# A change to a kernel

A Trainium2 kernel in Tile for eight cores. Each change is traced through the code before it is run; then its result is given, and at the end why.

## The inputs

From the reference program:

~~~python
kernel_name = 'mk_adj_ffn_d2_adj_r2_f5fae4'
~~~

The reference program's inputs, by name, type and shape, before any split over the cores:

~~~text
x: bfloat16 [1354, 256]
adj: bfloat16 [1354, 1354]
L0_gnn_W: bfloat16 [256]
L0_ffn_ln1_g: bfloat16 [256]
L0_ffn_ln1_b: bfloat16 [256]
L0_ffn_ln2_g: bfloat16 [256]
L0_ffn_ln2_b: bfloat16 [256]
L0_ffn_wq: bfloat16 [256, 256]
L0_ffn_bq: bfloat16 [256]
L0_ffn_wk: bfloat16 [256, 256]
L0_ffn_bk: bfloat16 [256]
L0_ffn_wv: bfloat16 [256, 256]
L0_ffn_bv: bfloat16 [256]
L0_ffn_wo: bfloat16 [256, 256]
L0_ffn_bo: bfloat16 [256]
L0_ffn_router_w: bfloat16 [256, 8]
L0_ffn_router_b: bfloat16 [8]
L0_ffn_w1: bfloat16 [8, 256, 1024]
L0_ffn_b1: bfloat16 [8, 1024]
L0_ffn_w2: bfloat16 [8, 1024, 256]
L0_ffn_b2: bfloat16 [8, 256]
L1_gnn_W: bfloat16 [256, 256]
L1_gnn_attn_l: bfloat16 [256, 1]
L1_gnn_attn_r: bfloat16 [256, 1]
L1_ffn_Wg: bfloat16 [256, 8]
L1_ffn_bg: bfloat16 [8]
L1_ffn_W1: bfloat16 [8, 256, 1024]
L1_ffn_b1: bfloat16 [8, 1024]
L1_ffn_W2: bfloat16 [8, 1024, 256]
L1_ffn_b2: bfloat16 [8, 256]
~~~

## The kernel

This version passes the check below. Parts that the changes do not touch are left out, as marked.

~~~python
import numpy as np
import concourse.bass as bass
from concourse import mybir
AF = mybir.ActivationFunctionType
ALU = mybir.AluOpType
AX = mybir.AxisListType
BF = mybir.dt.bfloat16
F16 = mybir.dt.float16
F32 = mybir.dt.float32
N = 1354
T = 170
H = 85
R8 = 8
NP = T * R8
D = 256
E = 8
FF = 1024
CAP = 271
GROUPS = [list(range(8))]
def input_shard_spec():
    ax = ("core_a", "core_b", "hbm")
    return {
        "L0_ffn_wq": (None, ax),
        "L0_ffn_wk": (None, ax),
        "L0_ffn_wv": (None, ax),
        "L0_ffn_bq": (ax,),
        "L0_ffn_bk": (ax,),
    }
def kernel(tc, ins, outs):
    nc = tc.nc
    out = outs[0]
    V, S, G, PE, SY = nc.vector, nc.scalar, nc.gpsimd, nc.tensor, nc.sync
    pools = [tc.sbuf_pool(name="sb", bufs=1), tc.psum_pool(name="ps", bufs=1)]
    sb = pools[0].__enter__()
    pp = pools[1].__enter__()
    mbufs, cbufs = [3], [2]
    def st(shape, dt, name):
        return sb.tile(shape, dt, name=name)
    def pm(shape, dt=F32):
        return pp.tile(shape, dt, name="m", tag="m", bufs=mbufs[0])
    def pc(shape, dt=F32):
        return pp.tile(shape, dt, name="c", tag="c", bufs=cbufs[0])
    def sync_dep(a, b):
        tc.add_manual_dep(a.ins, b.ins.name,
                          mybir.DependencyInfo(mybir.DependencyClass.Sync, mybir.DependencyReason.DATA),
                          reason="order")
    CT, CI, CL = 128, 213, 597
    CW = CL + 8
# ... lines 49 to 57 left out
    def dims(q, *ds):
        ds = list(ds) + [(c_one[q], c_one[q])] * 4
        return ds[:4]
# ... lines 61 to 63 left out
    off6 = nc.s_assert_within(SY.snap(pid * T + 164 - ((pid + 1) // 8) * 6), 0, 1348,
                              skip_runtime_bounds_check_because="164 + 170 * pid, and 1348 for the last core")
    def load_rows(dst, src):
        a = SY.dma_start(out=dst[:, 0, :], in_=src[bass.ds(base, H), :])
        SY.dma_start(out=dst[0:79, 1, :], in_=src[bass.ds(base + H, 79), :])
        SY.dma_start(out=dst[79:85, 1, :], in_=src[bass.ds(off6, 6), :])
    xo = st([H, 2, D], BF, "xo")
    load_rows(xo, ins["x"])
    ad = sb.tile([H, 2, NP], BF, name="ad", tag="big2", bufs=1)
# ... lines 73 to 77 left out
    S.dma_start(out=gw0[:], in_=ins["L0_gnn_W"][:].unsqueeze(0).to_broadcast([H, D]))
    cst = st([128, CW], F16, "cst")
    S.dma_start(out=cst[:], in_=cst_d[:])
# ... lines 81 to 83 left out
    idb = st([128, 128], BF, "idb")
    S.activation(idb[:], ident, AF.Copy)
    iob = st([H, T], BF, "iob")
    ltr = st([128, H], F16, "ltr")
    def col2(name, src):
        t = st([128, 2], BF, name)
        S.dma_start(out=t[:], in_=src.rearrange("(k p) -> p k", p=128))
        return t, st([128, 2], F32, name + "f")
    g1c_, g1c = col2("g1c", ins["L0_ffn_ln1_g"][:])
    b1c_, b1c = col2("b1c", ins["L0_ffn_ln1_b"][:])
# ... lines 94 to 117 left out
    rb0 = st([1, 8], BF, "rb0")
    rw1 = st([128, 2, 8], BF, "rw1")
    rb1 = st([1, 8], BF, "rb1")
    eb1 = st([64, 128], BF, "eb1")
    eb2 = st([8, D], BF, "eb2")
    fb1 = st([64, 128], BF, "fb1")
    fb2 = st([8, D], BF, "fb2")
    gW = st([128, 2, D], BF, "gW")
    alb = st([128, D], BF, "alb")
    arb = st([128, D], BF, "arb")
    SY.dma_start(out=gW[:], in_=ins["L1_gnn_W"].rearrange("(k p) n -> p k n", p=128))
    SY.dma_start(out=alb[:], in_=ins["L1_gnn_attn_l"].rearrange("n o -> (n o)").unsqueeze(0).to_broadcast([128, D]))
    SY.dma_start(out=arb[:], in_=ins["L1_gnn_attn_r"].rearrange("n o -> (n o)").unsqueeze(0).to_broadcast([128, D]))
    g2r = st([H, D], BF, "g2r")
    b2r = st([H, D], BF, "b2r")
    def late_loads():
        return [
            (g2c_[:], ins["L0_ffn_ln2_g"][:].rearrange("(k p) -> p k", p=128)),
            (b2c_[:], ins["L0_ffn_ln2_b"][:].rearrange("(k p) -> p k", p=128)),
            (g2r[:], ins["L0_ffn_ln2_g"][:].unsqueeze(0).to_broadcast([H, D])),
            (b2r[:], ins["L0_ffn_ln2_b"][:].unsqueeze(0).to_broadcast([H, D])),
            (rw0[:], ins["L0_ffn_router_w"].rearrange("(k p) n -> p k n", p=128)),
            (rb0[:], ins["L0_ffn_router_b"][:].unsqueeze(0)),
            (eb1[:], ins["L0_ffn_b1"].rearrange("e (f p) -> (e f) p", p=128)),
            (eb2[:], ins["L0_ffn_b2"][:]),
            (rw1[:], ins["L1_ffn_Wg"].rearrange("(k p) n -> p k n", p=128)),
            (rb1[:], ins["L1_ffn_bg"][:].unsqueeze(0)),
            (fb1[:], ins["L1_ffn_b1"].rearrange("e (f p) -> (e f) p", p=128)),
            (fb2[:], ins["L1_ffn_b2"][:]),
        ]
    ones16 = st([1, 128], F16, "ones16")
    V.memset(ones16[:], 1.0)
    onesf = st([128, 8], F32, "onesf")
    V.memset(onesf[:], 1.0)
    onesq = st([128, 128], F16, "onesq")
    V.memset(onesq[:], 1.0)
    mhalf = st([128, 4], F32, "mhalf")
    V.memset(mhalf[:], -0.5)
    warm = st([1, 4], F32, "warm")
    V.memset(warm[:], 1.0)
    G.tensor_tensor(out=warm[:], in0=warm[:], in1=mhalf[0:1], op=ALU.pow)
    def table(fn, after):
        sync_dep(S.activation(warm[:], mhalf[0:1], fn), after)
    pool_later = []
    def late_pool(i):
        pool_later.append(i)
        return i
    w1 = [[sb.tile([128, 2, FF], BF, name=f"w1_0_{e}", tag=f"wsh{e}", bufs=1) for e in range(E)],
          [st([128, 2, FF], BF, f"w1_1_{e}") for e in range(E)]]
    w2 = [[st([128, 8, D], BF, f"w2_0_{e}") for e in range(E)], [None] * E]
    wnames = [("L0_ffn_w1", "L0_ffn_w2"), ("L1_ffn_W1", "L1_ffn_W2")]
    chain = []
    def weight_dma(dst, src, after=None):
        d = SY.dma_start(out=dst, in_=src)
        if after is not None and len(chain) < 3:
            sync_dep(d, after)
        if len(chain) >= 3:
            sync_dep(d, chain[-3])
        chain.append(d)
        return d
    def load_w1(l, e, after=None):
        src = ins[wnames[l][0]][e].rearrange("(k p) f -> p k f", p=128)
        for k in range(2):
            weight_dma(w1[l][e][:, k], src[:, k], after)
    def load_w2(l, e, after=None):
        src = ins[wnames[l][1]][e].rearrange("(f p) d -> p f d", p=128)
        for k in range(2):
            weight_dma(w2[l][e][:, 4 * k:4 * k + 4], src[:, 4 * k:4 * k + 4], after)
    def ln_stats(src, tag, eps=1e-5):
        mv = st([H, 2, 2], F32, "mv" + tag)
        for h in range(2):
            bs = st([H, 6], F32, f"bs{tag}{h}")
            V.bn_stats(bs[:], src[:, h, :])
            V.bn_aggr(mv[:, h, :], bs[:])
        rs = st([H, 2], F32, "rs" + tag)
        G.tensor_scalar(out=rs[:], in0=mv[:, :, 1], scalar1=eps, scalar2=None, op0=ALU.add)
        G.tensor_tensor(out=rs[:], in0=rs[:], in1=mhalf[0:H, 0:2], op=ALU.pow)
        return mv, rs
    def ln_half(src, tag, eps=1e-5):
        mv = st([H, 2], F32, "mv" + tag)
        bs = st([H, 6], F32, "bs" + tag)
        V.bn_stats(bs[:], src)
        V.bn_aggr(mv[:], bs[:])
        rs = st([H, 1], F32, "rs" + tag)
        V.tensor_scalar(out=rs[:], in0=mv[:, 1:2], scalar1=eps, scalar2=None, op0=ALU.add)
        G.tensor_tensor(out=rs[:], in0=rs[:], in1=mhalf[0:H, 0:1], op=ALU.pow)
        return mv, rs
    def norm_half(dst, src, mv, rs):
        return V.tensor_scalar(out=dst, in0=src, scalar1=mv[:, 0:1], scalar2=rs[:], op0=ALU.subtract, op1=ALU.mult)
    def normalize(dst, src, mv, rs):
        for h in range(2):
            i_ = V.tensor_scalar(out=dst[:, h, :], in0=src[:, h, :], scalar1=mv[:, h, 0:1], scalar2=rs[:, h:h + 1],
                                 op0=ALU.subtract, op1=ALU.mult)
        return i_
    zt_last = []
    def to_cols(z, tag, gc=None, bc=None):
# ... lines 214 to 218 left out
        if gc is None:
            V.tensor_copy(zt[:].rearrange("p k (h f) -> p k h f", h=2),
                          p[:, :, 0:256].rearrange("p k (h f) -> p k h f", h=2)[:, :, :, 0:H])
        else:
            for k in range(2):
                zt_last[:] = [V.tensor_scalar(out=zt[:, k, :].rearrange("p (h f) -> p h f", h=2),
# ... lines 225 to 229 left out
    war = st([128, 2, 2, 128], F16, "war")
    def gnn_prep(after, after2):
        junks = []
        sync_dep(G.tensor_copy(wax[:, :, 0:D], gW[:]), after)
        for k in range(2):
            junk = sb.tile([128, 4, T], F32, name="hb", tag="hb", bufs=2)[:].rearrange("p a b -> p (a b)")[:, 0:2 * D]
# ... lines 236 to 245 left out
    qa = sb.tile([128, NP], F16, name="qa", tag="qa", bufs=1)
    ka = sb.tile([128, 1408], F16, name="ka", tag="ka", bufs=1)
# ... lines 248 to 257 left out
    ET = mybir.EngineType
    lnx = []
    with tc.manual_schedule(engines={ET.DVE, ET.Pool}):
# ... lines 261 to 266 left out
    xall = sb.tile([H, R8, 2, D], F16, name="xall", tag="gat", bufs=1)
# ... lines 268 to 270 left out
    adjT = st([H, 16, T], BF, "adjT")
    for g in range(4):
        p = pp.tile([128, 4, 256], BF, name="m", tag="m", bufs=mbufs[0])
# ... lines 274 to 281 left out
        else:
            sync_dep(V.tensor_copy(a_dst, a_src), xwi[1])
    def warm_up(n, after):
        for _ in range(n):
            p = pm([128, 2, 512])
            sync_dep(PE.matmul(p[:, 0, :], onesq[:], cst[:, 0:512], start=True, stop=True), after)
    for _ in range(2):
        p = pc([128, 512])
        sync_dep(PE.matmul(p[:], onesq[:], cst[:, 0:512], start=True, stop=True), last_tr)
    x1 = sb.tile([H, 2, D], F32, name="x1", tag="r0", bufs=1)
# ... lines 292 to 294 left out
        for jt in range(16):
# ... lines 296 to 303 left out
    EPS = 1e-5
    sync_dep(S.activation(g1c[:], g1c_[:], AF.Copy, scale=float((1.0 + EPS) ** -0.5)), xwi[1])
    sync_dep(S.activation(b1c[:], b1c_[:], AF.Copy), xwi[1])
    z1 = sb.tile([H, 2, D], F16, name="z1", tag="zz", bufs=1)
# ... lines 308 to 310 left out
    with tc.manual_schedule(engines={ET.DVE, ET.Pool}):
# ... lines 312 to 326 left out
    hall = sb.tile([128, 2, NP], F16, name="hall", tag="big", bufs=1)
# ... lines 328 to 338 left out
    sync_dep(V.tensor_tensor(out=boe[:], in0=pb[:], in1=bor[:], op=ALU.add), zt1)
    warm_up(7, zt1)
    rr1 = st([H, 2], F32, "rr1")
    hres = sb.tile([H, 2, D], F32, name="hres", tag="r1", bufs=1)
    for h in range(2):
        sync_dep(G.tensor_scalar(out=rr1[:, h:h + 1], in0=mv1[h][:, 1:2], scalar1=EPS, scalar2=None, op0=ALU.add), zt1)
    G.tensor_tensor(out=rr1[:], in0=rr1[:], in1=mhalf[0:H, 0:2], op=ALU.pow)
# ... lines 346 to 351 left out
    first_qk = None
    def project(w_, p, cs):
        for k in range(2):
            m = PE.matmul(p, w_[:, k, :], hall[:, k, cs:cs + 340], start=k == 0, stop=k == 1)
        return m
# ... lines 357 to 371 left out
    def late_q(c):
        p = pa_.tile([128, 512], F32, name="st", tag="st", bufs=3)
        cs = 680 + c * 340
        project(wq2, p[:, 0:340], cs)
        S.activation(qa[:, cs:cs + 340], p[:, 0:340], AF.Identity, bias=bqs[:], scale=float(sc))
    def values():
        pv = pa_.tile([128, 512], F32, name="st", tag="st", bufs=3)[:, 0:352].rearrange("p (t d) -> p t d", d=32)
        for t in range(11):
            n = 128 if t < 10 else 74
            for k in range(2):
                PE.matmul(pv[0:n, t, :], hall[:, k, t * 128:t * 128 + n], wv[:, k, :], start=k == 0, stop=k == 1)
        S.activation(va[:, 0:10, 0:32], pv[:, 0:10, :], AF.Copy)
        S.activation(va[0:74, 10, 0:32], pv[0:74, 10, :], AF.Copy)
# ... lines 385 to 393 left out
    NQ = [128] * 10 + [80]
    GK = [range(0, 4), range(4, 8), range(8, 11)]
    ACC = [range(0, 3), range(3, 6), range(6, 9), range(9, 11)]
    mx = st([128, 11, 2], F32, "mx")
    mx16 = st([128, 11], F16, "mx16")
    ctxs = sb.tile([32, 2, 680], F16, name="ctxs", tag="big2", bufs=1)
# ... lines 400 to 402 left out
    def unit(t, u):
        n = NQ[t]
        p = pa_.tile([128, 2, 512], F32, name="sm", tag="sm", bufs=2)
        for i in range(2):
            PE.matmul(p[0:n, i, 0:340], qa[:, t * 128:t * 128 + n], ka[:, (2 * u + i) * 340:(2 * u + i + 1) * 340],
                      start=True, stop=True)
        if t < 2 and len(reds) > 1:
            g = pa_.tile([128, 512], F32, name="st", tag="st", bufs=3)
            sync_dep(PE.matmul(g[:, 0:256], hall[:, 0, 0:128], hall[:, 1, 0:256], start=True, stop=True), reds[-2])
        reds.append(V.reduce_max(mx[0:n, t, u:u + 1], p[0:n, :, 0:340], axis=AX.XY))
        for f in ([t] if u == 1 and t in (0, 10) else [t - 1] if u == 0 and t > 1 else []):
            V.tensor_tensor(out=mx16[0:NQ[f], f:f + 1], in0=mx[0:NQ[f], f, 0:1], in1=mx[0:NQ[f], f, 1:2], op=ALU.max)
    def row(t):
        n = NQ[t]
        p = pa_.tile([128, 512], F32, name="st", tag="st", bufs=3)
        PE.matmul(p[0:80, 0:n], mx16[0:n, t:t + 1].to_broadcast([n, 80]), ident[0:n, 0:n], start=True, stop=True)
        S.activation(qa[32:33, t * 128:t * 128 + n], p[32:33, 0:n], AF.Copy, scale=-1.0)
    def sim(t, g):
        n, ks = NQ[t], GK[g]
        p = pa_.tile([128, 4, 128], F32, name="st", tag="st", bufs=3)
        for i, kt in enumerate(ks):
            PE.matmul(p[:, i, 0:n], ka[:, kt * 128:kt * 128 + 128], qa[:, t * 128:t * 128 + n], start=True, stop=True)
        pts[t, g] = sb.tile([128, 4, 128], F16, name="pt", tag="pt", bufs=8)
        S.activation(pts[t, g][:, 0:len(ks), 0:n], p[:, 0:len(ks), 0:n], AF.Exp)
    def pvm(t, g):
# ... lines 428 to 430 left out
        if j == 0 and g == 0:
            accs[a] = pa_.tile([128, 3, 40], F32, name="acc", tag="acc", bufs=1)
# ... lines 433 to 436 left out
        if t == ACC[a][-1] and g == 2:
            rc = sb.tile([128, 3, 1], F32, name="rc", tag="rc", bufs=2)
# ... lines 439 to 442 left out
    def turn(a):
        p = pa_.tile([128, 512], F32, name="st", tag="st", bufs=3)
        PE.matmul(p[:, 0:128], cn[a % 2][:].rearrange("p j d -> p (j d)"), ident, start=True, stop=True)
        for j, t in enumerate(ACC[a]):
            f = ctxs[:].rearrange("p h n -> p (h n)")[:, t * 128:t * 128 + NQ[t]]
            if a == 3 and j == 0:
                V.tensor_copy(f, p[32 * j:32 * j + 32, 0:NQ[t]])
            else:
                last_ctx[:] = [S.activation(f, p[32 * j:32 * j + 32, 0:NQ[t]], AF.Copy)]
    LAT, COL = 130, 0.51
# ... lines 453 to 473 left out
        now, _, kind = min(cand)
# ... lines 475 to 519 left out
    def send_ctx():
        with tc.collective(replica_groups=GROUPS, shared_outs=[ctxg[:]], sems=1) as cc:
            inc = 0
            for h in range(2):
                cs = ctxs[:, h, :].rearrange("p (s f) -> p s f", s=8)
                inc += cc.remote_dma_broadcast_einops(ctxg[:, h], cs, remote_sem=cc.sems[0],
                                                      rearrange="R (p g) S f -> S (R p) g f", sizes={"g": 2})
            cc.wait_inc(cc.sems[0], inc, acquire=[ctxg[:]])
    with tc.manual_schedule(engines={ET.PE, ET.Activation, ET.DVE}):
# ... lines 529 to 532 left out
    sync_dep(S.activation(b2c[:], b2c_[:], AF.Copy), last_ctx[0])
    gnn_prep(first_qk, last_ctx[0])
    pools[1].__exit__(None, None, None)
    pools[1] = tc.psum_pool(name="pb", bufs=1, reuse_waits="tile")
    pp = pools[1].__enter__()
    mbufs[0], cbufs[0] = 1, 6
    xr = sb.tile([H, 2, D], F32, name="xr", tag="xr", bufs=1)
    h2 = st([128, 2, D], F16, "h2")
    sync_dep(G.memset(h2[64:128], 0.0), first_qk)
    z2 = sb.tile([H, 2, D], F16, name="z2", tag="zz", bufs=1)
    pat = [pc([H, D]) for _ in range(2)]
    for h in range(2):
        sync_dep(PE.matmul(pat[h][:], ones16[:, 0:H], boe[:], start=True, stop=False), last_ctx[0])
    send_ctx()
    h2T = st([128, 2, T], F16, "h2T")
    perm = sb.tile([128, 8, 2, T], BF, name="perm", tag="big2", bufs=1)
    mk0 = st([H, 2, 8], F16, "mk0")
    top0 = st([H, 2, 8], F32, "top0")
    with tc.manual_schedule(engines={ET.DVE, ET.Pool}):
        ln2 = []
        for h in range(2):
            for g in range(2):
                PE.matmul(pat[h][:], ctxg[:, h, g, :], wog[:, g, :], start=False, stop=g == 1)
            V.tensor_tensor(out=xa[:, h, :], in0=pat[h][:], in1=hres[:, h, :], op=ALU.add)
        for h in range(2):
            ln2.append(ln_half(xa[:, h, :], f"2{h}"))
        for h in range(2):
            zi = norm_half(z2[:, h, :], xa[:, h, :], *ln2[h])
            ps = [pc([128, H], F16) for _ in range(2)]
            for k in range(2):
                PE.transpose(ps[k][:], z2[:, h, k * 128:(k + 1) * 128], ident[0:H, 0:H])
            S.activation(h2T[:, 1, h * H:(h + 1) * H], ps[1][:], AF.Identity, bias=b2c[:, 1:2], scale=g2c[:, 1:2])
            V.tensor_scalar(out=h2T[:, 0, h * H:(h + 1) * H], in0=ps[0][:], scalar1=g2c[:, 0:1], scalar2=b2c[:, 0:1],
                            op0=ALU.mult, op1=ALU.add)
        for h in range(2):
            p = pc([H, 8])
            for k in range(2):
                PE.matmul(p[:], h2T[:, k, h * H:(h + 1) * H], rw0[:, k, :], start=k == 0, stop=False)
            PE.matmul(p[:], ones16[:, 0:H], rb0[:], start=False, stop=True)
            V.max(top0[:, h, :], p[:])
            V.tensor_scalar(out=mk0[:, h, :], in0=p[:], scalar1=top0[:, h, 1:2], scalar2=None, op0=ALU.is_ge)
        pcn = pc([16, 8])
        for h in range(2):
            PE.matmul(pcn[:], onesq[0:H, 0:16], mk0[:, h, :], start=h == 0, stop=h == 1)
# ... lines 577 to 580 left out
        for h in range(2):
            V.tensor_tensor(out=h2[0:H, h], in0=z2[:, h], in1=g2r[:], op=ALU.mult)
            V.tensor_tensor(out=h2[0:H, h], in0=h2[0:H, h], in1=b2r[:], op=ALU.add)
        G.tensor_tensor(out=xr[:], in0=x1[:], in1=xa[:], op=ALU.add)
    cal = st([128, 8], F16, "cal")
    with tc.collective(replica_groups=GROUPS, shared_outs=[cal[:]], sems=1) as cc:
        inc = cc.remote_dma_broadcast_einops(cal[:], cnt[:], remote_sem=cc.sems[0], repeat="R p e -> S (R p) e")
        cc.wait_inc(cc.sems[0], inc, acquire=[cal[:]])
    mki = st([H, 2, 8], F32, "mki")
    V.tensor_tensor(out=mki[:], in0=mk0[:], in1=iota[:, 0:8].unsqueeze(1).to_broadcast([H, 2, 8]), op=ALU.mult)
    pcu = [pc([H, 8]) for _ in range(2)]
    PE.matmul(pcu[0][:], tri_, mk0[:, 0, :], start=True, stop=False)
    PE.matmul(pcu[1][:], onesq[0:H, 0:H], mk0[:, 0, :], start=True, stop=False)
    PE.matmul(pcu[1][:], tri_, mk0[:, 1, :], start=False, stop=False)
    for h in range(2):
        PE.matmul(pcu[h][:], ltr[:], cal[:], start=False, stop=True)
    for h in range(2):
        V.scalar_tensor_tensor(out=scr[:, h, 0:8], in0=pcu[h][:], scalar=CAP + 0.5, in1=mki[:, h, :],
                               op0=ALU.is_lt, op1=ALU.mult)
    best = st([H, 2], F32, "best")
    V.reduce_max(best[:], scr[:], axis=AX.X)
    oh = st([H, 2, 8], F16, "oh")
    V.tensor_tensor(out=oh[:], in0=scr[:, :, 0:8], in1=best[:].unsqueeze(2).to_broadcast([H, 2, 8]), op=ALU.is_equal)
    def router(hT, rw, rb, tag):
        lg = st([H, 2, 8], F32, "lg" + tag)
        top = st([H, 2, 8], F32, "top" + tag)
        p = pc([H, 2, 8])
        for h in range(2):
            for k in range(2):
                PE.matmul(p[:, h, :], hT[:, k, h * H:(h + 1) * H], rw[:, k, :], start=k == 0, stop=False)
            PE.matmul(p[:, h, :], ones16[:, 0:H], rb[:], start=False, stop=True)
        mk = st([H, 2, 8], F16, "mk" + tag)
        for h in range(2):
            V.max(top[:, h, :], p[:, h, :])
            V.tensor_scalar(out=mk[:, h, :], in0=p[:, h, :], scalar1=top[:, h, 1:2], scalar2=None, op0=ALU.is_ge)
        V.tensor_copy(lg[:], p[:])
        return lg, top, mk
    WHY = "counts of at most 170 tokens and their running sums"
    ysc = [st([128, 2, T], F16, f"ysc{i}") for i in range(2)]
    for i in range(2):
        sync_dep(G.memset(ysc[i][:], 0.0), first_qk)
    def sparse_moe(l, z, mk, choices, wsel, act, b1r, b2r_, res, dst, after_first):
        tg = str(l)
        nst = 2 if l == 0 else 3
        tot = 128 * nst
        pq = pc([128, 8])
        for h in range(2):
            PE.matmul(pq[:], onesq[0:H, :], mk[:, h, :], start=h == 0, stop=h == 1)
        pu = pc([H, 2, 8])
        PE.matmul(pu[:, 0, :], tri_, mk[:, 0, :], start=True, stop=True)
        PE.matmul(pu[:, 1, :], onesq[0:H, 0:H], mk[:, 0, :], start=True, stop=False)
        PE.matmul(pu[:, 1, :], tri_, mk[:, 1, :], start=False, stop=True)
        off = st([128, 8], F32, "off" + tg)
        inc = st([128, 8], F32, "inc" + tg)
# ... lines 635 to 638 left out
        def onehot(e):
            for h in range(2):
                V.tensor_scalar(out=perm[0:H, e, h, :], in0=iob[:], scalar1=rk[:, h, e:e + 1], scalar2=None,
                                op0=ALU.is_equal)
        with tc.manual_schedule(engines={ET.DVE}):
            V.tensor_scalar(out=ci[:], in0=pq[0:1, :], scalar1=1.0, scalar2=None, op0=ALU.max)
            V.tensor_tensor(out=rk[:], in0=pu[:], in1=mk[:], op=ALU.mult)
            V.tensor_copy(ct[:], pq[:])
            onehot(0)
            V.tensor_tensor_scan(out=inc[:], data0=onesf[:], data1=ct[:], initial=0.0, op0=ALU.mult, op1=ALU.add)
            onehot(1)
            V.tensor_tensor(out=off[:], in0=inc[:], in1=ct[:], op=ALU.subtract)
            onehot(2)
            V.tensor_copy(co[:], off[0:1])
            for e in range(3, 6):
                onehot(e)
        _, vn = nc.values_load_multi_w_load_instructions(ci[0:1, 0:8], engines=[ET.PE, ET.Activation, ET.DVE],
                                                         min_val=1, max_val=T, skip_runtime_bounds_check_because=WHY)
        _, vo = nc.values_load_multi_w_load_instructions(co[0:1, 0:8], engines=[ET.Pool, ET.DVE],
                                                         min_val=0, max_val=340, skip_runtime_bounds_check_because=WHY)
        srp = [PE.shape_register(8 * l + e) for e in range(8)]
# ... lines 660 to 669 left out
        def dyn(i):
            for m_ in moves:
                if m_.ins.engine == i.ins.engine:
                    tc.add_manual_dep(i.ins, m_.ins.name,
                                      mybir.DependencyInfo(mybir.DependencyClass.NoSync, mybir.DependencyReason.DATA),
                                      reason="shape")
            return i
        pb_ = pc([128, 64], BF)
        PE.transpose(pb_[:], b1r[:], idb[0:64, 0:64])
        b1c_ = st([128, 8, 8], F32, "b1c" + tg)
        S.activation(b1c_[:].rearrange("p e f -> p (e f)"), pb_[:], AF.Copy)
        xs = sb.tile([128, 8, 2, T], BF, name="xs" + tg, tag="big", bufs=1)
        def gather(e):
            if e >= 6:
                onehot(e)
            p = pc([128, 2, T])
            for k in range(2):
                for h in range(2):
                    dyn(PE.matmul(p[:, k, 0:T].shape_from_register(srp[e]), z[:, h, k * 128:(k + 1) * 128],
                                  perm[:, e, h, :].shape_from_register(srp[e]), start=h == 0, stop=h == 1))
            dyn(S.activation(xs[:, e, :, 0:T].shape_from_register(sra[e]), p[:, :, 0:T].shape_from_register(sra[e]), AF.Copy))
        slot = [0, 1, 4, 5, 2, 3, 6, 7]
        def first(e):
            he = sb.tile([128, 8, T], BF, name="he", tag="he", bufs=2)
            hb = sb.tile([128, 4, T], F32, name="hb", tag="hb", bufs=2)
            for fp in range(4):
                p = pc([128, 2, T])
                for i in range(2):
                    f = 2 * fp + i
# ... lines 699 to 701 left out
                for i in range(2):
                    f = 2 * fp + i
                    if fp % 2:
                        dyn(S.activation(he[:, fp + 3 + i, :].shape_from_register(srs[e]),
                                         p[:, i, :].shape_from_register(srs[e]), act, bias=b1c_[:, e, f:f + 1]))
                    else:
                        dyn(V.tensor_scalar(out=hb[:, fp + i, :].shape_from_register(srv[e]),
                                            in0=p[:, i, :].shape_from_register(srv[e]),
                                            scalar1=b1c_[:, e, f:f + 1], scalar2=None, op0=ALU.add))
                if fp == 2:
                    dyn(S.activation(he[:, 0:4, :].shape_from_register(sr4[e]), hb[:].shape_from_register(sr4[e]), act))
            return he
        yp = sb.tile([128, 2, 512], F16, name="yp" + tg, tag="yp", bufs=1)
        G.memset(yp[:], 0.0)
        def second(e, he):
            p = pc([128, 2, T])
            for d in range(2):
                for f in range(8):
                    dyn(PE.matmul(p[:, d, 0:T].shape_from_register(srp[e]), w2[l][e][:, f, d * 128:(d + 1) * 128],
                                  he[:, slot[f], :].shape_from_register(srp[e]), start=f == 0, stop=f == 7))
            dyn(S.activation(ysc[e % 2][:].shape_from_register(sra[e]), p[:].shape_from_register(sra[e]), AF.Copy))
            if e == E - 1:
                return V.tensor_copy(yp[:, :, bass.ds(vo[e], T)], ysc[e % 2][:])
            return G.tensor_copy(yp[:, :, bass.ds(vo[e], T)], ysc[e % 2][:])
        gp = st([H, 2, 8], F32, "gp" + tg)
        pw = sb.tile([H, 2, 384], F16, name="pw" + tg, tag="pw", bufs=1)
        pwT = sb.tile([128, 2, 3, H], F16, name="pwT" + tg, tag="pwT", bufs=1)
        wT8 = st([8, 2, H], F16, "wT8" + tg)
        def places():
            V.tensor_tensor(out=gp[:], in0=rk[:], in1=off[0:H].unsqueeze(1).to_broadcast([H, 2, 8]), op=ALU.add)
            for c, (cm_, wt) in enumerate(choices):
                cp = st([H, 2, 8], F32, f"cp{tg}{c}")
                V.tensor_tensor(out=cp[:], in0=gp[:], in1=cm_, op=ALU.mult)
                ps_ = st([H, 2], F32, f"ps{tg}{c}")
                V.reduce_sum(ps_[:], cp[:], axis=AX.X)
                for h in range(2):
                    if c == 0:
                        V.tensor_scalar(out=pw[:, h, 0:tot], in0=iota[:, 0:tot], scalar1=ps_[:, h:h + 1],
                                        scalar2=None if wt is None else wt[:, h:h + 1], op0=ALU.is_equal,
                                        **({} if wt is None else {"op1": ALU.mult}))
                    else:
                        t_ = sb.tile([H, tot], F16, name="pwt", tag="pwt", bufs=2)
                        V.tensor_scalar(out=t_[:], in0=iota[:, 0:tot], scalar1=ps_[:, h:h + 1], scalar2=wt[:, h:h + 1],
                                        op0=ALU.is_equal, op1=ALU.mult)
                        V.tensor_tensor(out=pw[:, h, 0:tot], in0=pw[:, h, 0:tot], in1=t_[:], op=ALU.add)
        def places2():
            pt_ = pm([128, 2, 1024], F16)
            for h in range(2):
                for st_ in range(nst):
                    PE.transpose(pt_[:, h, st_ * 128:st_ * 128 + H], pw[:, h, st_ * 128:(st_ + 1) * 128], ident[0:H, 0:H])
                PE.transpose(pt_[0:8, h, 512:512 + H], wsel[:, h, :], ident[0:H, 0:H])
            for h in range(2):
                V.tensor_copy(pwT[:, h, 0:nst], pt_[:, h, 0:tot].rearrange("p (s f) -> p s f", s=nst)[:, :, 0:H])
            V.tensor_copy(wT8[:], pt_[0:8, :, 512:512 + H])
        gather(0)
        gather(1)
        hes = {}
        for e in range(E):
            hes[e] = first(e)
            if e + 2 < E:
                gather(e + 2)
            if e:
                second(e - 1, hes[e - 1])
            if e == 5:
                places()
            if e == 7:
                places2()
        after_first()
        last_copy = second(E - 1, hes[E - 1])
        if l == 0:
            table(AF.Exp, last_copy)
        py_ = pm([128, 2, 1024], F16)
        yr = sb.tile([128, 3, D], F16, name="yr" + tg, tag="yr", bufs=1)
# ... lines 775 to 779 left out
        if nst == 3:
            S.activation(yr[:, 2, :], py_[:, 1, 0:256], AF.Copy)
        pys = []
        for h in range(2):
            p = pc([H, D])
            PE.matmul(p[:], wT8[:, h, :], b2r_[:], start=True, stop=False)
            for st_ in range(nst):
                PE.matmul(p[:], pwT[:, h, st_, :], yr[:, st_, :], start=False, stop=st_ == nst - 1)
            pys.append(p)
        for h in range(2):
            V.tensor_tensor(out=dst[:, h, :], in0=pys[h][:], in1=res[:, h, :], op=ALU.add)
    def load_l1():
        for e in range(E):
            load_w1(1, e)
        for e in range(E):
            w2[1][e] = sb.tile([128, 8, D], BF, name=f"w2_1_{e}", tag=f"wsh{e}", bufs=1)
            load_w2(1, e)
    x3 = sb.tile([H, 2, D], F32, name="x3", tag="r1", bufs=1)
    sparse_moe(0, h2, oh, [(oh[:], None)], oh, AF.Gelu, eb1, eb2, xr, x3, load_l1)
    z3 = sb.tile([H, 2, D], F16, name="z3", tag="zz", bufs=1)
    fT = st([128, 2, 2, H], F16, "fT")
    hg = st([H, 2, 258], F16, "hg")
    sync_dep(G.memset(hg[:, :, 0:1], 1.0), first_qk)
    a2h = st([128, 2], F32, "a2h")
    x3m = sb.tile([H, 2, D], F32, name="x3m", tag="xr", bufs=1)
    a1b = st([128, T], F32, "a1b")
    na1b = st([128, T], F32, "na1b")
    with tc.manual_schedule(engines={ET.DVE, ET.Pool}):
        ln3 = [ln_half(x3[:, h, :], f"3{h}") for h in range(2)]
        pa1 = pc([128, T])
        for h in range(2):
            norm_half(z3[:, h, :], x3[:, h, :], *ln3[h])
            ps = [pc([128, H], F16) for _ in range(2)]
            for k in range(2):
                PE.transpose(ps[k][:], z3[:, h, k * 128:(k + 1) * 128], ident[0:H, 0:H])
            S.activation(fT[:, h, 1, :], ps[1][:], AF.Copy)
            V.tensor_copy(fT[:, h, 0, :], ps[0][:])
        for h in range(2):
            p = pc([H, 257])
            for k in range(2):
                PE.matmul(p[:], fT[:, h, k, :], wax[:, k, :], start=k == 0, stop=k == 1)
            pa2 = pc([128, H])
            for k in range(2):
                PE.matmul(pa2[:], war[:, k, 1, :], fT[:, h, k, :], start=k == 0, stop=k == 1)
            if h:
                V.tensor_copy(hg[:, h, 1:258], p[:])
            else:
                S.activation(hg[:, h, 1:258], p[:], AF.Copy)
            V.reduce_max(a2h[:, h:h + 1], pa2[:], axis=AX.X)
        G.tensor_scalar(out=x3m[:], in0=x3[:], scalar1=-1.0, scalar2=None, op0=ALU.add)
    for h in range(2):
        for k in range(2):
            pl1 = PE.matmul(pa1[:, h * H:(h + 1) * H], war[:, k, 0, :], fT[:, h, k, :], start=k == 0, stop=k == 1)
    gall = sb.tile([H, R8, 2, 258], F16, name="gall", tag="gat", bufs=1)
    a2all = st([128, 8, 2], F32, "a2all")
    with tc.collective(replica_groups=GROUPS, shared_outs=[gall[:], a2all[:]], sems=1) as cc:
        inc = cc.remote_dma_broadcast_einops(a2all[:], a2h[:], remote_sem=cc.sems[0], repeat="R p f -> S p R f")
        inc += cc.remote_dma_broadcast_einops(gall[:], hg[:], remote_sem=cc.sems[0], repeat="R p h f -> S p R h f")
        cc.wait_inc(cc.sems[0], inc, acquire=[gall[:], a2all[:]])
    V.tensor_copy(a1b[:], pa1[:])
    V.tensor_scalar(out=na1b[:], in0=a1b[:], scalar1=-1.0, scalar2=None, op0=ALU.mult)
    warm_up(6, pl1)
    M = st([128, 1], F32, "M")
    uA = st([128, T], F32, "uA")
    uC = st([128, T], F32, "uC")
    bj = st([H, 16], F32, "bj")
    bj2 = st([H, 16], F32, "bj2")
    Ab = st([128, T], BF, "Ab")
    Bj = st([H, 16], F32, "Bj")
    PT = sb.tile([H, 16, T], BF, name="PT", tag="big", bufs=1)
    x4 = sb.tile([H, 2, D], F32, name="x4", tag="r0", bufs=1)
    pg = [pc([H, 257]) for _ in range(2)]
    ngrp = 4
    z4 = st([128, 2, D], F16, "z4")
    sync_dep(G.memset(z4[64:128], 0.0), first_qk)
    h4T = st([128, 2, T], F16, "h4T")
    with tc.manual_schedule(engines={ET.DVE, ET.Pool, ET.Activation}):
        V.reduce_max(M[:], a2all[:].rearrange("p r h -> p (r h)"), axis=AX.X)
        V.tensor_scalar(out=bj[:], in0=gall[:, :, :, 257].rearrange("p r h -> p (r h)"), scalar1=M[0:H], scalar2=0.0,
                        op0=ALU.subtract, op1=ALU.min)
        V.tensor_scalar(out=uC[:], in0=na1b[:], scalar1=M[:], scalar2=0.0, op0=ALU.subtract, op1=ALU.min)
        V.tensor_scalar(out=uA[:], in0=a1b[:], scalar1=M[:], scalar2=0.0, op0=ALU.add, op1=ALU.min)
        S.activation(bj2[:], bj[:], AF.Copy, scale=0.2)
        tA, tC = {}, {}
        def expo(g, q, dst, src, b):
            jt = g * 4 + q
            S.activation(dst[g][:, q, :], src[0:H], AF.Exp, bias=b[:, jt:jt + 1], scale=0.8)
        byA = {0: (0, 1), 1: (0, 1), 2: (0, 1), 3: ()}
        for g in range(ngrp):
            tC[g] = sb.tile([H, 4, T], BF, name="t1", tag="t1", bufs=2)
            tA[g] = sb.tile([H, 4, T], BF, name="t2", tag="t2", bufs=2)
            for q in range(4):
                expo(g, q, tC, uC, bj2)
                if q in byA[g]:
                    expo(g, q, tA, uA, bj)
            if g == 0:
                S.activation(Bj[:], bj[:], AF.Exp)
                S.activation(Ab[:], uA[:], AF.Exp, scale=0.8)
        for g in range(ngrp):
            na = len(byA[g])
            if na:
                V.tensor_tensor(out=tA[g][:, 0:na], in0=tA[g][:, 0:na], in1=tC[g][:, 0:na], op=ALU.max)
            for q in range(na, 4):
                jt = g * 4 + q
                V.scalar_tensor_tensor(out=tA[g][:, q, :], in0=Ab[0:H], scalar=Bj[:, jt:jt + 1], in1=tC[g][:, q, :],
                                       op0=ALU.mult, op1=ALU.max)
            V.tensor_tensor(out=PT[:, g * 4:g * 4 + 3, :], in0=tA[g][:, 0:3], in1=adjT[:, g * 4:g * 4 + 3, :], op=ALU.mult)
            (V if g == 3 else G).tensor_tensor(out=PT[:, g * 4 + 3, :], in0=tA[g][:, 3], in1=adjT[:, g * 4 + 3, :], op=ALU.mult)
        for jt in range(16):
            for h in range(2):
                PE.matmul(pg[h][:], PT[:, jt, h * H:(h + 1) * H], gall[:, jt // 2, jt % 2, 0:257], start=jt == 0, stop=jt == 15)
        dn = st([H, 2], F32, "dn")
        rd = st([H, 2], F32, "rd")
        vm = st([H, 2, D], F32, "vm")
        vp = st([H, 2, D], F32, "vp")
        for h in range(2):
            V.tensor_scalar(out=dn[:, h:h + 1], in0=pg[h][:, 0:1], scalar1=1e-9, scalar2=None, op0=ALU.add)
        V.reciprocal(rd[:], dn[:])
        for h in range(2):
            V.tensor_scalar(out=vm[:, h], in0=pg[h][:, 1:257], scalar1=rd[:, h:h + 1], scalar2=0.0, op0=ALU.mult, op1=ALU.min)
            S.activation(vp[:, h], pg[h][:, 1:257], AF.Relu, scale=rd[:, h:h + 1])
            S.activation(vm[:, h], vm[:, h], AF.Exp)
            G.tensor_tensor(out=vp[:, h], in0=vp[:, h], in1=x3m[:, h], op=ALU.add)
        ln4 = []
        for h in range(2):
            V.tensor_tensor(out=x4[:, h], in0=vm[:, h], in1=vp[:, h], op=ALU.add)
            ln4.append(ln_half(x4[:, h], f"4{h}"))
        for h in range(2):
            norm_half(z4[0:H, h, :], x4[:, h, :], *ln4[h])
            ps = [pc([128, H], F16) for _ in range(2)]
            for k in range(2):
                PE.transpose(ps[k][:], z4[0:H, h, k * 128:(k + 1) * 128], ident[0:H, 0:H])
            S.activation(h4T[:, 1, h * H:(h + 1) * H], ps[1][:], AF.Copy)
            V.tensor_copy(h4T[:, 0, h * H:(h + 1) * H], ps[0][:])
    lg1, top1, mk1 = router(h4T, rw1, rb1, "1")
    cmb = st([H, 2, 8], F32, "cmb")
    for h in range(2):
        nm = st([H, 1], F32, f"nm{h}")
        V.tensor_scalar(out=nm[:], in0=top1[:, h, 0:1], scalar1=-1.0, scalar2=None, op0=ALU.mult)
        ex = st([H, 8], F32, f"ex{h}")
        exi = S.activation(ex[:], lg1[:, h, :], AF.Exp, bias=nm[:])
        sm = st([H, 1], F32, f"sm{h}")
        V.reduce_sum(sm[:], ex[:], axis=AX.X)
        rp = st([H, 1], F32, f"rp{h}")
        V.reciprocal(rp[:], sm[:])
        V.tensor_scalar(out=cmb[:, h, :], in0=ex[:], scalar1=rp[:], scalar2=None, op0=ALU.mult)
    table(AF.Gelu_apprx_tanh, exi)
    s1 = st([H, 2, 2, 8], F32, "s1")
    wt1 = st([H, 2, 2], F32, "wt1")
    tw = st([H, 2, 8], F32, "tw")
    V.tensor_tensor(out=s1[:, 0], in0=lg1[:], in1=top1[:, :, 0:1].to_broadcast([H, 2, 8]), op=ALU.is_ge)
    V.tensor_tensor(out=s1[:, 1], in0=mk1[:], in1=s1[:, 0], op=ALU.subtract)
    for c in range(2):
        V.tensor_tensor(out=tw[:], in0=cmb[:], in1=s1[:, c], op=ALU.mult)
        V.reduce_sum(wt1[:, c, :], tw[:], axis=AX.X)
    wsel = st([H, 2, 8], F16, "wsel")
    V.tensor_tensor(out=wsel[:], in0=cmb[:], in1=mk1[:], op=ALU.mult)
    yo = st([H, 2, D], BF, "yo")
    sparse_moe(1, z4, mk1, [(s1[:, c], wt1[:, c, :]) for c in range(2)], wsel, AF.Gelu_apprx_tanh, fb1, fb2, x4, yo, lambda: None)
    yall = sb.tile([H, R8, 2, D], BF, name="yall", tag="gat", bufs=1)
    with tc.collective(replica_groups=GROUPS, shared_outs=[yall[:]], sems=1) as cc:
        inc = cc.remote_dma_broadcast_einops(yall[:], yo[:], remote_sem=cc.sems[0], repeat="R p h f -> S p R h f")
        cc.wait_inc(cc.sems[0], inc, acquire=[yall[:]])
    ya = yall[:].rearrange("p r h f -> p (r h) f")
    SY.dma_start(out=out[0:680, :].rearrange("(t p) d -> p t d", p=H), in_=ya[:, 0:8, :])
    S.dma_start(out=out[680:1275, :].rearrange("(t p) d -> p t d", p=H), in_=ya[:, 8:15, :])
    SY.dma_start(out=out[1275:1354, :], in_=ya[0:79, 15, :])
    pools[1].__exit__(None, None, None)
    pools[0].__exit__(None, None, None)
~~~

## The check

Each version is built for the chip and then run in the instruction-level simulator with its race detector on. The run must end, and the outputs must be finite and agree with the reference within bounds. A version can fail by a data race, a semaphore race, a deadlock, NaN or inf, wrong values, a read of memory that it has not written, or a refusal by the build. The simulator fills memory that was never written with NaN and refuses most reads of bytes that still belong to an earlier tile. Tile gives a tile its slot at its first write; tiles of one tag take their slots in the order in which the code first writes them, while other ready work may be reordered; a deadlock over slots is found when the kernel is built.

## Change 1, to the kernel above

~~~diff
--- before.py
+++ after.py
@@ -149,6 +149,8 @@
     V.memset(ones16[:], 1.0)
     onesf = st([128, 8], F32, "onesf")
     V.memset(onesf[:], 1.0)
+    ones32 = st([1, H], F32, "ones32")
+    V.memset(ones32[:], 1.0)
     onesq = st([128, 128], F16, "onesq")
     V.memset(onesq[:], 1.0)
     mhalf = st([128, 4], F32, "mhalf")
@@ -601,25 +603,12 @@
     V.reduce_max(best[:], scr[:], axis=AX.X)
     oh = st([H, 2, 8], F16, "oh")
     V.tensor_tensor(out=oh[:], in0=scr[:, :, 0:8], in1=best[:].unsqueeze(2).to_broadcast([H, 2, 8]), op=ALU.is_equal)
-    def router(hT, rw, rb, tag):
-        lg = st([H, 2, 8], F32, "lg" + tag)
-        top = st([H, 2, 8], F32, "top" + tag)
-        p = pc([H, 2, 8])
-        for h in range(2):
-            for k in range(2):
-                PE.matmul(p[:, h, :], hT[:, k, h * H:(h + 1) * H], rw[:, k, :], start=k == 0, stop=False)
-            PE.matmul(p[:, h, :], ones16[:, 0:H], rb[:], start=False, stop=True)
-        mk = st([H, 2, 8], F16, "mk" + tag)
-        for h in range(2):
-            V.max(top[:, h, :], p[:, h, :])
-            V.tensor_scalar(out=mk[:, h, :], in0=p[:, h, :], scalar1=top[:, h, 1:2], scalar2=None, op0=ALU.is_ge)
-        V.tensor_copy(lg[:], p[:])
-        return lg, top, mk
     WHY = "counts of at most 170 tokens and their running sums"
     ysc = [st([128, 2, T], F16, f"ysc{i}") for i in range(2)]
     for i in range(2):
         sync_dep(G.memset(ysc[i][:], 0.0), first_qk)
-    def sparse_moe(l, z, mk, choices, wsel, act, b1r, b2r_, res, dst, after_first):
+    def sparse_moe(l, z, mk, choices, wsel, act, b1r, b2r_, res, dst, after_first,
+                   early=lambda: None, late=lambda: None):
         tg = str(l)
         nst = 2 if l == 0 else 3
         tot = 128 * nst
@@ -647,6 +636,7 @@
             onehot(0)
             V.tensor_tensor_scan(out=inc[:], data0=onesf[:], data1=ct[:], initial=0.0, op0=ALU.mult, op1=ALU.add)
             onehot(1)
+            early()
             V.tensor_tensor(out=off[:], in0=inc[:], in1=ct[:], op=ALU.subtract)
             onehot(2)
             V.tensor_copy(co[:], off[0:1])
@@ -762,6 +752,8 @@
                 gather(e + 2)
             if e:
                 second(e - 1, hes[e - 1])
+            if e == 3:
+                late()
             if e == 5:
                 places()
             if e == 7:
@@ -816,15 +808,12 @@
             V.tensor_copy(fT[:, h, 0, :], ps[0][:])
         for h in range(2):
             p = pc([H, 257])
+            pa2 = pc([128, H])
+            for k in range(2):
+                PE.matmul(pa2[:], war[:, k, 1, :], fT[:, h, k, :], start=k == 0, stop=k == 1)
             for k in range(2):
                 PE.matmul(p[:], fT[:, h, k, :], wax[:, k, :], start=k == 0, stop=k == 1)
-            pa2 = pc([128, H])
-            for k in range(2):
-                PE.matmul(pa2[:], war[:, k, 1, :], fT[:, h, k, :], start=k == 0, stop=k == 1)
-            if h:
-                V.tensor_copy(hg[:, h, 1:258], p[:])
-            else:
-                S.activation(hg[:, h, 1:258], p[:], AF.Copy)
+            S.activation(hg[:, h, 1:258], p[:], AF.Copy)
             V.reduce_max(a2h[:, h:h + 1], pa2[:], axis=AX.X)
         G.tensor_scalar(out=x3m[:], in0=x3[:], scalar1=-1.0, scalar2=None, op0=ALU.add)
     for h in range(2):
@@ -838,6 +827,12 @@
         cc.wait_inc(cc.sems[0], inc, acquire=[gall[:], a2all[:]])
     V.tensor_copy(a1b[:], pa1[:])
     V.tensor_scalar(out=na1b[:], in0=a1b[:], scalar1=-1.0, scalar2=None, op0=ALU.mult)
+    eps_row = st([1, 257], F32, "eps_row")
+    sync_dep(G.memset(eps_row[:], 0.0), first_qk)
+    sync_dep(G.memset(eps_row[:, 0:1], 1e-9), first_qk)
+    pg = [pc([H, 257]) for _ in range(2)]
+    for h in range(2):
+        sync_dep(PE.matmul(pg[h][:], ones32[:], eps_row[:], start=True, stop=False), pl1)
     warm_up(6, pl1)
     M = st([128, 1], F32, "M")
     uA = st([128, T], F32, "uA")
@@ -848,7 +843,6 @@
     Bj = st([H, 16], F32, "Bj")
     PT = sb.tile([H, 16, T], BF, name="PT", tag="big", bufs=1)
     x4 = sb.tile([H, 2, D], F32, name="x4", tag="r0", bufs=1)
-    pg = [pc([H, 257]) for _ in range(2)]
     ngrp = 4
     z4 = st([128, 2, D], F16, "z4")
     sync_dep(G.memset(z4[64:128], 0.0), first_qk)
@@ -864,7 +858,9 @@
         def expo(g, q, dst, src, b):
             jt = g * 4 + q
             S.activation(dst[g][:, q, :], src[0:H], AF.Exp, bias=b[:, jt:jt + 1], scale=0.8)
-        byA = {0: (0, 1), 1: (0, 1), 2: (0, 1), 3: ()}
+        byA = {0: (), 1: (), 2: (), 3: (0, 1)}
+        S.activation(Bj[:], bj[:], AF.Exp)
+        S.activation(Ab[:], uA[:], AF.Exp, scale=0.8)
         for g in range(ngrp):
             tC[g] = sb.tile([H, 4, T], BF, name="t1", tag="t1", bufs=2)
             tA[g] = sb.tile([H, 4, T], BF, name="t2", tag="t2", bufs=2)
@@ -872,9 +868,6 @@
                 expo(g, q, tC, uC, bj2)
                 if q in byA[g]:
                     expo(g, q, tA, uA, bj)
-            if g == 0:
-                S.activation(Bj[:], bj[:], AF.Exp)
-                S.activation(Ab[:], uA[:], AF.Exp, scale=0.8)
         for g in range(ngrp):
             na = len(byA[g])
             if na:
@@ -883,23 +876,29 @@
                 jt = g * 4 + q
                 V.scalar_tensor_tensor(out=tA[g][:, q, :], in0=Ab[0:H], scalar=Bj[:, jt:jt + 1], in1=tC[g][:, q, :],
                                        op0=ALU.mult, op1=ALU.max)
-            V.tensor_tensor(out=PT[:, g * 4:g * 4 + 3, :], in0=tA[g][:, 0:3], in1=adjT[:, g * 4:g * 4 + 3, :], op=ALU.mult)
-            (V if g == 3 else G).tensor_tensor(out=PT[:, g * 4 + 3, :], in0=tA[g][:, 3], in1=adjT[:, g * 4 + 3, :], op=ALU.mult)
-        for jt in range(16):
-            for h in range(2):
-                PE.matmul(pg[h][:], PT[:, jt, h * H:(h + 1) * H], gall[:, jt // 2, jt % 2, 0:257], start=jt == 0, stop=jt == 15)
-        dn = st([H, 2], F32, "dn")
+            if g == 3:
+                for q in (0, 2):
+                    V.tensor_tensor(out=PT[:, g * 4 + q:g * 4 + q + 2, :], in0=tA[g][:, q:q + 2],
+                                    in1=adjT[:, g * 4 + q:g * 4 + q + 2, :], op=ALU.mult)
+            else:
+                V.tensor_tensor(out=PT[:, g * 4:g * 4 + 3, :], in0=tA[g][:, 0:3], in1=adjT[:, g * 4:g * 4 + 3, :], op=ALU.mult)
+                G.tensor_tensor(out=PT[:, g * 4 + 3, :], in0=tA[g][:, 3], in1=adjT[:, g * 4 + 3, :], op=ALU.mult)
+        for g in range(ngrp):
+            for h, q in [(h, q) for h in range(2) for q in range(4)] if g == 3 else [(h, q) for q in range(4) for h in range(2)]:
+                jt = g * 4 + q
+                pgi = PE.matmul(pg[h][:], PT[:, jt, h * H:(h + 1) * H], gall[:, jt // 2, jt % 2, 0:257], start=False, stop=jt == 15)
+            if g < 3:
+                warm_up(3, pgi)
         rd = st([H, 2], F32, "rd")
         vm = st([H, 2, D], F32, "vm")
         vp = st([H, 2, D], F32, "vp")
         for h in range(2):
-            V.tensor_scalar(out=dn[:, h:h + 1], in0=pg[h][:, 0:1], scalar1=1e-9, scalar2=None, op0=ALU.add)
-        V.reciprocal(rd[:], dn[:])
-        for h in range(2):
+            V.reciprocal(rd[:, h:h + 1], pg[h][:, 0:1])
             V.tensor_scalar(out=vm[:, h], in0=pg[h][:, 1:257], scalar1=rd[:, h:h + 1], scalar2=0.0, op0=ALU.mult, op1=ALU.min)
             S.activation(vp[:, h], pg[h][:, 1:257], AF.Relu, scale=rd[:, h:h + 1])
             S.activation(vm[:, h], vm[:, h], AF.Exp)
-            G.tensor_tensor(out=vp[:, h], in0=vp[:, h], in1=x3m[:, h], op=ALU.add)
+        for h in range(2):
+            (G if h else V).tensor_tensor(out=vp[:, h], in0=vp[:, h], in1=x3m[:, h], op=ALU.add)
         ln4 = []
         for h in range(2):
             V.tensor_tensor(out=x4[:, h], in0=vm[:, h], in1=vp[:, h], op=ALU.add)
@@ -911,31 +910,43 @@
                 PE.transpose(ps[k][:], z4[0:H, h, k * 128:(k + 1) * 128], ident[0:H, 0:H])
             S.activation(h4T[:, 1, h * H:(h + 1) * H], ps[1][:], AF.Copy)
             V.tensor_copy(h4T[:, 0, h * H:(h + 1) * H], ps[0][:])
-    lg1, top1, mk1 = router(h4T, rw1, rb1, "1")
-    cmb = st([H, 2, 8], F32, "cmb")
-    for h in range(2):
-        nm = st([H, 1], F32, f"nm{h}")
-        V.tensor_scalar(out=nm[:], in0=top1[:, h, 0:1], scalar1=-1.0, scalar2=None, op0=ALU.mult)
-        ex = st([H, 8], F32, f"ex{h}")
-        exi = S.activation(ex[:], lg1[:, h, :], AF.Exp, bias=nm[:])
-        sm = st([H, 1], F32, f"sm{h}")
-        V.reduce_sum(sm[:], ex[:], axis=AX.X)
-        rp = st([H, 1], F32, f"rp{h}")
-        V.reciprocal(rp[:], sm[:])
-        V.tensor_scalar(out=cmb[:, h, :], in0=ex[:], scalar1=rp[:], scalar2=None, op0=ALU.mult)
-    table(AF.Gelu_apprx_tanh, exi)
+    plg = [pc([H, 8]) for _ in range(2)]
+    top1 = st([H, 2, 8], F32, "top1")
+    mk1 = st([H, 2, 8], F16, "mk1")
+    nm = st([H, 2], F32, "nm")
+    ex = st([H, 2, 8], F32, "ex")
     s1 = st([H, 2, 2, 8], F32, "s1")
     wt1 = st([H, 2, 2], F32, "wt1")
-    tw = st([H, 2, 8], F32, "tw")
-    V.tensor_tensor(out=s1[:, 0], in0=lg1[:], in1=top1[:, :, 0:1].to_broadcast([H, 2, 8]), op=ALU.is_ge)
-    V.tensor_tensor(out=s1[:, 1], in0=mk1[:], in1=s1[:, 0], op=ALU.subtract)
-    for c in range(2):
-        V.tensor_tensor(out=tw[:], in0=cmb[:], in1=s1[:, c], op=ALU.mult)
-        V.reduce_sum(wt1[:, c, :], tw[:], axis=AX.X)
+    sm = st([H, 2], F32, "sm")
+    cmb = st([H, 2, 8], F32, "cmb")
     wsel = st([H, 2, 8], F16, "wsel")
-    V.tensor_tensor(out=wsel[:], in0=cmb[:], in1=mk1[:], op=ALU.mult)
+    with tc.manual_schedule(engines={ET.DVE}):
+        for h in range(2):
+            for k in range(2):
+                PE.matmul(plg[h][:], h4T[:, k, h * H:(h + 1) * H], rw1[:, k, :], start=k == 0, stop=False)
+            PE.matmul(plg[h][:], ones16[:, 0:H], rb1[:], start=False, stop=True)
+            V.max(top1[:, h, :], plg[h][:])
+            V.tensor_scalar(out=mk1[:, h, :], in0=plg[h][:], scalar1=top1[:, h, 1:2], scalar2=None, op0=ALU.is_ge)
+            V.tensor_scalar(out=nm[:, h:h + 1], in0=top1[:, h, 0:1], scalar1=-1.0, scalar2=None, op0=ALU.mult)
+            exi = S.activation(ex[:, h, :], plg[h][:], AF.Exp, bias=nm[:, h:h + 1])
+    table(AF.Gelu_apprx_tanh, exi)
+    def first_choice():
+        for h in range(2):
+            V.tensor_scalar(out=s1[:, 0, h], in0=plg[h][:], scalar1=top1[:, h, 0:1], scalar2=None, op0=ALU.is_ge)
+    def weights():
+        V.reduce_sum(sm[:], ex[:], axis=AX.X)
+        V.reciprocal(sm[:], sm[:])
+        for h in range(2):
+            V.tensor_scalar(out=cmb[:, h, :], in0=ex[:, h, :], scalar1=sm[:, h:h + 1], scalar2=None, op0=ALU.mult)
+        V.tensor_tensor(out=s1[:, 1], in0=mk1[:], in1=s1[:, 0], op=ALU.subtract)
+        tw = st([H, 2, 8], F32, "tw")
+        for c in range(2):
+            V.tensor_tensor(out=tw[:], in0=cmb[:], in1=s1[:, c], op=ALU.mult)
+            V.reduce_sum(wt1[:, c, :], tw[:], axis=AX.X)
+        V.tensor_tensor(out=wsel[:], in0=cmb[:], in1=mk1[:], op=ALU.mult)
     yo = st([H, 2, D], BF, "yo")
-    sparse_moe(1, z4, mk1, [(s1[:, c], wt1[:, c, :]) for c in range(2)], wsel, AF.Gelu_apprx_tanh, fb1, fb2, x4, yo, lambda: None)
+    sparse_moe(1, z4, mk1, [(s1[:, c], wt1[:, c, :]) for c in range(2)], wsel, AF.Gelu_apprx_tanh, fb1, fb2, x4, yo, lambda: None,
+               first_choice, weights)
     yall = sb.tile([H, R8, 2, D], BF, name="yall", tag="gat", bufs=1)
     with tc.collective(replica_groups=GROUPS, shared_outs=[yall[:]], sems=1) as cc:
         inc = cc.remote_dma_broadcast_einops(yall[:], yo[:], remote_sem=cc.sems[0], repeat="R p h f -> S p R h f")
~~~

### Trace

1. Hunks in the diff's order.
 - `ones32`: a new [1, 85] F32 SBUF tile and a VectorE memset.
 - `router` is removed; `sparse_moe` gains `early` and `late`.
 - `early()` is placed after `onehot(1)` in the DVE manual block; `late()` after `second` at e == 3.
 - `fT` products: `pa2` is written before `p` (tag "c"); both `hg` copies go to ScalarE.
 - `eps_row` [1, 257] F32 is new; the `pg` tiles move up and get a start matmul.
 - `byA` becomes `{0: (), 1: (), 2: (), 3: (0, 1)}`; the `Bj` and `Ab` activations move before the loop (tags "t1", "t2", two slots each).
 - The `PT` products of g = 3 split in two; `pg` accumulates by group with `start=False`; `warm_up(3, pgi)` uses tag "m".
 - `dn` goes; the reciprocal reads PSUM; the `vp` add for h = 0 moves to VectorE.
 - Layer 1 routing is rewritten with two `plg` tiles (tag "c"), `first_choice` and `weights`.

2. `ones32` and `eps_row`: does each have a writer before its read? `V.memset(ones32[:], 1.0)` fills all 85 values. `G.memset(eps_row[:], 0.0)` and then `G.memset(eps_row[:, 0:1], 1e-9)` overlap in column 0, and the overlap is a tracked write-after-write. Both are SBUF tiles, which GpSimd may write. The matmul has K = 1, M = 85, N = 257, with F32 on both sides; its output is 1028 bytes, inside one 2 KiB bank. Every byte read is written.

3. `pg` accumulation: does the new start matmul keep the sums? The first matmul in each bank has `start=True`, and all 16 later ones have `start=False`, with `stop=jt == 15`. The Trainium skill's PSUM page says that a first matmul clears the written-bits over its whole bank, on the 32-partition quadrants that it writes, and overwrites, and later ones add where the bit is set. `pg[0]` and `pg[1]` are separate tiles of tag "c", so separate banks; `warm_up` writes tag "m". Column 0 gets the sum plus 1e-9, the same as the removed `dn`; columns 1 to 256 get zero added. For g = 3 the order is h = 0 with q 0..3, then h = 1 with q 0..3, and each half stops at jt = 15. The sums are right.

4. Slots of tag "c" (six): at the `pg` start, `pa1` is read by `V.tensor_copy(a1b[:], pa1[:])`, earlier in the code. The LN4 part takes 2 `pg` and up to 4 `ps`, six in all. Then come `plg` (2), `pq`, `pu`, `pb_` and one gather tile, six again; a further gather tile can take a `plg` slot once `first_choice` has read it. That read needs only `plg` and `top1`, both earlier on DVE. The exchange of `pa2` and `p` changes the order of first writes, but the consumers of both follow without needing a later slot. No cycle over "c".

5. Layer 1 routing: are `s1`, `wt1` and `wsel` written before use? `first_choice` writes `s1[:, 0, h]` at `early()`. `weights` runs at e == 3 and writes `s1[:, 1]`, `wt1` and `wsel`. `places()` at e == 5 reads `s1` and `wt1`, and `places2()` at e == 7 reads `wsel`. `reduce_sum(sm[:], ex[:])` takes [85, 2, 8] to [85, 2]. `ex` comes from `plg` with bias `nm`, as before. ScalarE and VectorE reads of one `plg` bank are kept apart by the tracked bank dependences. Closed by the line `if e == 3:`.

6. Tags "t1" and "t2", before the change. Both have `bufs=2`. ACT is in manual order: for g = 0, 1, 2 it writes `tC[g]` and, with `byA` (0, 1), also `tA[g]`; g = 3 writes only `tC[3]`. First writes of "t2" in the code are therefore `tA[0]`, `tA[1]`, `tA[2]` on ACT, then `tA[3]` on DVE. `tC[2]` and `tA[2]` wait for DVE to finish group 0, whose tiles already hold slots. No cycle there.

7. The same tags after the change. In the first loop, trips g = 0, 1, 2 call only `expo(g, q, tC, uC, bj2)`, because `q in byA[g]` is false. The calls to `sb.tile` for `tA[0]`, `tA[1]` and `tA[2]` give them no slot, since a slot comes at the first write. On trip g = 3, q = 0, `tC[3]` is written and then `expo(g, q, tA, uA, bj)` writes `tA[3]`. Only in the second loop does DVE write `tA[0]`, through `V.scalar_tensor_tensor(out=tA[g][:, q, :], ...)` with `na = 0`. First writes of "t2" in code order are now `tA[3]`, `tA[0]`, `tA[1]`, `tA[2]`.

8. Can `tA[3]` be written first? ACT stands in `manual_schedule(engines={ET.DVE, ET.Pool, ET.Activation})`, so its order is the code's: the four writes of `tC[0]`, four of `tC[1]`, four of `tC[2]`, then `tC[3]` q = 0, then `tA[3]` q = 0. Tag "t1" has two slots: `tC[0]` and `tC[1]` take them. `tC[2]` needs the release of `tC[0]`, whose readers are the four DVE instructions of group 0, `in1=tC[g][:, q, :]`. Those instructions write `tA[0]`, so they need a "t2" slot for `tA[0]`. The order of first writes puts `tA[0]` behind `tA[3]`, and `tA[3]` stands behind `tC[2]` on ACT.

9. The ring closes: `tC[2]` waits for DVE group 0; DVE group 0 waits for the slot of `tA[0]`; `tA[0]` waits for the first write of `tA[3]`; `tA[3]` waits on ACT behind `tC[2]`. No other engine breaks it. A free second slot in "t2" does not help, because the obstacle is the order of first writes and not the count. Manual order on ACT also rules out moving `tA[3]` ahead of `tC[2]`.

10. Remaining places. The `PT` split at g = 3 covers q 0..1 and 2..3, so all four columns are written. The removed `dn` has no remaining reader: `V.reciprocal(rd[:, h:h + 1], pg[h][:, 0:1])` takes its place, one PSUM input to SBUF. The `vp` add on VectorE for h = 0 reads `vp` and `x3m`, both in SBUF and starting at partition 0. `warm_up(3, pgi)` waits on an earlier PE matmul only.

11. Weighing: values, operands and "c" slots close. The cycle between "t1" and "t2" follows from the `byA` line under the fixed ACT and DVE orders, and does not depend on timing. It should be met while the kernel is built, before any simulation. The forecast is a deadlock over slots; what remains in doubt is only how strictly first-write order is kept across engines.

Verdict before the run: it deadlocks (chance of passing: 6 in 100).

### Result

The version deadlocked.

~~~text
concourse.bass_interp.DeadlockException: Deadlock detected!
Tile yall_2696 (needed by I-2697, InstRemoteDMABroadcastHostgenTriggerAnt from kernel.py::951) is waiting for a slot of tag 'gat' of pool 'sb' (bufs=1); all of that tag's slots are held by gall_1866.
Tile t1_1927 (needed by I-1929, InstActivation from kernel.py::860) is waiting for a slot of tag 't1' (without tag= or offset=, a tile's tag is its name) of pool 'sb' (bufs=2); all of that tag's slots are held by t1_1915, t1_1921.
If the tiles on a line above must be live at the same time, raise bufs= for their tag or give some of them another tag.
Core 0, ins I-1930, InstActivation from kernel.py::860 deadlocked waiting for instruction I-1929, InstActivation from kernel.py::860 to start in instruction I-1930
Core 0, ins I-1931, InstActivation from kernel.py::860 deadlocked waiting for instruction I-1930, InstActivation from kernel.py::860 to start in instruction I-1931
Core 0, ins I-1939, InstActivation from kernel.py::860 deadlocked waiting 
~~~

## Trying a fix

Steps 7 to 9 found this ring: t1_1927 is `tC[2]`, and t1_1915 and t1_1921 are `tC[0]` and `tC[1]`. yall_2696 only waits downstream on gall_1866; the message is cut. `tA[0]` to `tA[2]` must be first written before `tA[3]`; merging the two loops supplies that.

~~~diff
--- before.py
+++ after.py
@@ -869,5 +869,4 @@
                 if q in byA[g]:
                     expo(g, q, tA, uA, bj)
-        for g in range(ngrp):
             na = len(byA[g])
             if na:
~~~

Each engine keeps its own order, but the first writes of t2 become `tA[0]`, `tA[1]`, `tA[2]`, `tA[3]`. For its slot `tC[2]` then waits for group 0 only, and `tC[3]` and `tA[3]` for group 1; `tA[3]` also follows the first write of `tA[2]`, in group 2, which needs `tC[2]`; none of these needs a later ACT write. No tile or byte is added. The remaining risk is a fault hidden so far, in the six c slots around `plg` or in the new `pg` start; both look closed, so passing is likely. Chance of passing: 88 in 100.

The patched version passed the check.

The run confirms that joining the loops removes the deadlock; the patched version was not run on a chip. The patch cures the fault: no engine in manual order changes its order, and nothing of the change is given up. The try's "`tA[0]` to `tA[2]` must be first written before `tA[3]`" is too strict. With the shared tag "t2", only `tA[0]` and `tA[1]` must come before `tA[3]`: the ScalarE writes ahead of `tA[3]` wait, over "t1", for groups 0 and 1, and for nothing of group 2. By the same reading a tag of its own for `tA[3]` would also open the ring; neither variant was run. The change's other hunks ran together and are not proven singly.

## Why change 1 failed

The rule that decides, given with the check, is that tiles of one tag are first written in the order in which the code writes them, and that a slot comes at the first write, not at the `sb.tile` call. Before the change `byA` held (0, 1) for g = 0, 1 and 2, so ScalarE itself wrote `tA[0]`, `tA[1]` and `tA[2]` in the first loop, and `tA[3]` came last.

On a chip. The build stops while the instructions are being ordered, so no program exists and nothing reaches a chip.

The trace in hindsight. The forecast was right. Steps 7 to 9 decided it: the "t2" first-write order, `tC[2]` blocked on ScalarE, and the ring back to `tA[0]`. The message confirms the blocked "t1" slot; the "t2" half is not named there and rests on the stated first-write rule, and the patched version, which changes that order, passed.

Four steps hold a false or incomplete sentence. Step 5 says that `ex` comes from `plg` "as before", but before the change it was read from `lg1`, the SBUF copy of the logits. Step 4 calls `plg` and `top1` "both earlier on DVE", but `plg` is written by PE matmuls, and its slot is free only after the ScalarE `Exp` has read it as well. Step 6 lets `tA[2]` wait for DVE alone, but before the change GpSimd also reads column 3 of `tA[0]`, so that slot waits for GpSimd too. Step 10 says `warm_up(3, pgi)` "waits on an earlier PE matmul only". Each of the three matmuls in a call also needs a slot of tag "m", of which this pool has one (`mbufs[0], cbufs[0] = 1, 6`), and reads `onesq` and `cst`. None of these sentences changes the ring.

The patched version keeps the other changed code of change 1, so steps 2 to 5 met no objection from the simulator on the inputs of the check.

To carry over. When a change moves the first write of a tile, to another place in the code or to another engine, list the first writes of its tag in code order. Check that none waits on work that needs a later tile of the list; here the wait ran through another tag's slots and a manually scheduled engine.
